# A change to a kernel

A Trainium2 kernel in raw Bass. Each change is traced through the code before it is run; then its result is given, and at the end why.

## The inputs

The reference program's inputs, by name, type and shape:

~~~text
r_dense_x: float32 [2048, 128]
ids: int32 [2048, 26]
tbl_0: float32 [1250, 128]
tbl_1: float32 [125000, 128]
tbl_2: float32 [1000, 128]
tbl_3: float32 [1000, 128]
tbl_4: float32 [12500, 128]
tbl_5: float32 [1250, 128]
tbl_6: float32 [12500, 128]
tbl_7: float32 [12500, 128]
tbl_8: float32 [1250, 128]
tbl_9: float32 [1250, 128]
tbl_10: float32 [12500, 128]
tbl_11: float32 [12500, 128]
tbl_12: float32 [1250, 128]
tbl_13: float32 [12500, 128]
tbl_14: float32 [1000, 128]
tbl_15: float32 [1000, 128]
tbl_16: float32 [12500, 128]
tbl_17: float32 [1000, 128]
tbl_18: float32 [12500, 128]
tbl_19: float32 [1250, 128]
tbl_20: float32 [1250, 128]
tbl_21: float32 [1250, 128]
tbl_22: float32 [1000, 128]
tbl_23: float32 [1000, 128]
tbl_24: float32 [1250, 128]
tbl_25: float32 [1000, 128]
W_top1: float32 [479, 512]
b_top1: float32 [512]
W_top2: float32 [512, 256]
b_top2: float32 [256]
W_top3: float32 [256, 1]
~~~

## The kernel

This version passes the check below.

~~~python
from contextlib import ExitStack
import numpy as np
import concourse.bass as bass
from concourse import mybir
F32 = mybir.dt.float32
F32R = mybir.dt.float32r
I32 = mybir.dt.int32
ALU = mybir.AluOpType
ACT = mybir.ActivationFunctionType
P = 128
D = 128
TABLES = 26
F = TABLES + 1
FPAD = 32
HID1, HID2 = 512, 256
HALF = 2 * P
KEPT = 6
CHUNKS, VROWS = 8, 125
PAIRS = KEPT // 2
GATHERED = TABLES - KEPT
TURN = 4
TURNS = GATHERED // TURN
ROWS_IN = 16 * TURN
Z_COLS = [(1, 8), (9, 6), (15, 6), (21, 6)]
Z_WIDTH = 8
GROUP = 4
BATCH = 8
BATCHES = P // GROUP // BATCH
RECTS = [(0, 2, 3, 5), (0, 5, 3, 8), (1, 0, 3, 11), (1, 3, 3, 14), (2, 0, 3, 18), (2, 3, 3, 20),
         (3, 0, 3, 24), (3, 3, 3, 26), (0, 0, 2, 2)]
RECT_AT = [sum(r[3] for r in RECTS[:n]) for n in range(len(RECTS))]
ZP_ROWS = [P, P, RECT_AT[-1], D]
ZP_CHUNKS = len(ZP_ROWS)
USES = 4 * TURNS + 2 * PAIRS
TURN_USE = [2, 8, 15, 21]
PAIR_USE = [[0, 1, 7], [13, 14, 20]]
MLP_OUTS = HID1 // P + HID2 // P + 1
def turn_use(i, r):
    return TURN_USE[r % 4] + USES * (r // 4)
def pair_use(a, p):
    return PAIR_USE[a % 2][p] + USES * (a // 2)
def bass_dlrm_tower(nc, dense_t, ids_gathered, ids_kept, gathered, kept, w1, b1, w2, b2, w3, out):
    B = ids_gathered.shape[0]
    LOOPS = B // P // 4
    with ExitStack() as ctx:
        def sb(name, shape, dt=F32):
            return ctx.enter_context(nc.sbuf_tensor(name, shape, dt))
        def pb(name, shape):
            return ctx.enter_context(nc.psum_tensor(name, shape, F32))
        def sem(name):
            return ctx.enter_context(nc.semaphore(name))
        ident = sb("ident", [P, P])
        nought, turnstile = sb("nought", [P, 1]), sb("turnstile", [P, 4])
        row_int, row_no = sb("row_int", [P, CHUNKS], I32), sb("row_no", [P, CHUNKS])
        table_hi = sb("table_hi", [VROWS, KEPT, CHUNKS, D], F32R)
        table_lo = sb("table_lo", [VROWS, KEPT, CHUNKS, D], F32R)
        ids_now = sb("ids_now", [P, 4, GATHERED], I32)
        rows = sb("rows", [P, 4, GATHERED, D])
        ids_row = sb("ids_row", [P, 2, KEPT, HALF], I32)
        hot = sb("hot", [P, 2, CHUNKS, HALF], F32R)
        stage = [sb(f"stage{i}", [P, KEPT + 1, HALF]) for i in range(2)]
        feat = [sb(f"feat{i}", [P, P, FPAD]) for i in range(2)]
        z = [sb(f"z{i}", [P, Z_WIDTH, HALF]) for i in range(2)]
        zp = [sb(f"zp{i}", [P, ZP_CHUNKS, HALF]) for i in range(2)]
        w1_sb = sb("w1_sb", [P, ZP_CHUNKS, HID1])
        w2_sb = sb("w2_sb", [P, HID1 // P, HID2])
        w3_sb = sb("w3_sb", [P, HID2 // P])
        b1_sb = sb("b1_sb", [P, HID1 // P])
        b2_sb = sb("b2_sb", [P, HID2 // P])
        hid1 = sb("hid1", [P, HID1 // P, HALF])
        hid2 = sb("hid2", [P, HID2 // P, HALF])
        y = sb("y", [1, HALF])
        ps_feat = [pb(f"ps_feat{i}", [P, 512]) for i in range(2)]
        ps_gram = [pb(f"ps_gram{i}", [P, BATCH, P]) for i in range(2)]
        ps_mlp = [pb(f"ps_mlp{i}", [P, 512]) for i in range(2)]
        constants_set = sem("constants_set")
        ident_ready = sem("ident_ready")
        row_no_ready = sem("row_no_ready")
        pads_ready = sem("pads_ready")
        weights_landed = sem("weights_landed")
        table_landed = [sem(f"table_landed{n}") for n in range(KEPT)]
        hi_ready, lo_ready = sem("hi_ready"), sem("lo_ready")
        ids_landed = [sem(f"ids_landed{r}") for r in range(4)]
        rows_landed = [[sem(f"rows_landed{r}_{n}") for n in range(TURNS)] for r in range(4)]
        passed = sem("passed")
        ids_row_landed = [sem(f"ids_row_landed{a}") for a in range(2)]
        dense_landed = [sem(f"dense_landed{a}") for a in range(2)]
        hot_built = sem("hot_built")
        hot_used = sem("hot_used")
        turned = sem("turned")
        emptied = [sem("emptied0"), sem("emptied1")]
        staged_used = sem("staged_used")
        gram_done = sem("gram_done")
        z_copied = [sem("z_copied0"), sem("z_copied1")]
        packed = [sem("packed0"), sem("packed1")]
        mlp_done = sem("mlp_done")
        mlp_copied = sem("mlp_copied")
        y_written = sem("y_written")
        y_free = sem("y_free")
        block = ctx.enter_context(nc.Block())
        PACK_IN = 16 * (len(RECTS) + 1)
        def lent(n):
            if n < 4:
                return z[n // 2][0:VROWS, 4 * (n % 2):4 * (n % 2 + 1), :].rearrange("p c d -> p (c d)")
            return rows[0:VROWS, 3, CHUNKS * (n - 4):CHUNKS * (n - 3), :].rearrange("p c d -> p (c d)")
        @block.sync
        def _(sp):
            def load_ids(at, r):
                sp.dma_start(ids_now[:, r, :], ids_gathered[bass.ds(at, P), :]).then_inc(ids_landed[r], 16)
            def load_half(at, a):
                sp.dma_start(ids_row[:, a, :, :], ids_kept[:, bass.ds(at, HALF)].partition_broadcast(P)
                             ).then_inc(ids_row_landed[a], 16)
            def load_dense(at, a):
                sp.dma_start(stage[a][:, KEPT, :], dense_t[:, bass.ds(at, HALF)]).then_inc(dense_landed[a], 16)
            def pack(i, a):
                for e in range(2):
                    sp.wait_ge(z_copied[e], BATCHES // 2 * (4 * i + 2 * a + 2))
                for (q, c, width, height), at in zip(RECTS, RECT_AT):
                    sp.dma_start(zp[a][at:at + height, 0:width, :],
                                 z[a][FPAD * q:FPAD * q + height, c:c + width, :]).then_inc(packed[a], 16)
                sp.dma_start(zp[a][:, ZP_CHUNKS - 1, :], dense_t[:, bass.ds((2 * i + a) * HALF, HALF)]
                             ).then_inc(packed[a], 16)
            def load_table(n):
                sp.dma_start(lent(n), kept[n].rearrange("(p c) d -> p (c d)", c=CHUNKS)
                             ).then_inc(table_landed[n], 16)
            load_ids(0, 0)
            for n in range(4):
                load_table(n)
            load_half(0, 0)
            for n in range(4, KEPT):
                load_table(n)
            load_ids(P, 1)
            load_dense(0, 0)
            load_half(HALF, 1)
            load_ids(2 * P, 2)
            load_dense(HALF, 1)
            load_ids(3 * P, 3)
            sp.dma_start(w1_sb[:], w1).then_inc(weights_landed, 16)
            sp.dma_start(w2_sb[:], w2.rearrange("(k p) m -> p k m", p=P)).then_inc(weights_landed, 16)
            sp.dma_start(w3_sb[:], w3).then_inc(weights_landed, 16)
            sp.dma_start(b1_sb[:], b1).then_inc(weights_landed, 16)
            sp.dma_start(b2_sb[:], b2).then_inc(y_free, 16)
            with sp.Fori(0, LOOPS - 1) as i:
                for a in range(2):
                    sp.wait_ge(hot_built, KEPT * (2 * i + a + 1))
                    load_half((2 * i + a + 2) * HALF, a)
                    for r in range(2 * a, 2 * a + 2):
                        for n in range(TURNS):
                            sp.wait_ge(rows_landed[r][n], ROWS_IN * (i + 1))
                        load_ids((4 * i + r + 4) * P, r)
                    sp.wait_ge(staged_used, 2 * (2 * i + a + 1))
                    load_dense((2 * i + a + 2) * HALF, a)
                    pack(i, a)
            pack(LOOPS - 1, 0)
            pack(LOOPS - 1, 1)
        @block.gpsimd
        def _(pool):
            def gather(i, r):
                pool.wait_ge(ids_landed[r], 16 * (i + 1))
                nc.gpsimd.tensor_tensor(turnstile[:, r:r + 1], nought[:], nought[:], ALU.add).then_inc(passed, 1)
                for n in range(TURNS):
                    for f in range(TURN * n, TURN * (n + 1)):
                        nc.gpsimd.indirect_dma_start(
                            rows[:, r, f, :], None, gathered[f],
                            bass.IndirectOffsetOnAxis(ap=ids_now[:, r, f:f + 1], axis=0),
                        ).then_inc(rows_landed[r][n], 16)
            nc.gpsimd.iota(row_int[:], [[1, CHUNKS]], base=0, channel_multiplier=CHUNKS).then_inc(row_no_ready, 1)
            pool.wait_ge(constants_set, 2)
            nc.gpsimd.affine_select(out=ident[:], in_=ident[:], compare_op=ALU.not_equal, fill=1.0, base=0,
                                    pattern=[[-1, P]], channel_multiplier=1).then_inc(ident_ready, 1)
            for r in range(4):
                if r == 3:
                    pool.wait_ge(hi_ready, KEPT)
                    pool.wait_ge(lo_ready, KEPT)
                gather(0, r)
            with pool.Fori(1, LOOPS) as i:
                for r in range(4):
                    pool.wait_ge(turned, TURNS * (4 * i + r - 3))
                    pool.wait_ge(passed, 4 * i + r)
                    gather(i, r)
        def emptied_before(use, i, bank):
            return USES // 2 * i + (use - bank + 1) // 2
        @block.tensor
        def _(pe):
            def bank_free(use, i):
                if use >= 2 or not isinstance(i, int) or i > 0:
                    pe.wait_ge(emptied[use % 2], emptied_before(use, i, use % 2))
            def turn(i, r):
                for n in range(TURNS):
                    use = turn_use(i, r) + n
                    pe.wait_ge(rows_landed[r % 4][n], ROWS_IN * (i + r // 4 + 1))
                    bank_free(use, i)
                    for k in range(TURN):
                        mm = nc.tensor.transpose(ps_feat[use % 2][:, k * P:(k + 1) * P],
                                                 rows[:, r % 4, TURN * n + k, :], ident[:])
                    mm.then_inc(turned, 1)
            def look_up(i, a, p):
                use = pair_use(a, p)
                bank_free(use, i)
                for k in range(2):
                    pe.wait_ge(hot_built, KEPT * (2 * i + a) + 2 * p + k + 1)
                    for c in range(CHUNKS):
                        for table in (table_hi, table_lo):
                            mm = nc.tensor.matmul(ps_feat[use % 2][:, k * HALF:(k + 1) * HALF],
                                                  table[:, 2 * p + k, c, :], hot[0:VROWS, k, c, :],
                                                  start=(c == 0 and table is table_hi),
                                                  stop=(c == CHUNKS - 1 and table is table_lo))
                    mm.then_inc(hot_used, 1)
            def products(i, r, ms):
                if ms[0] == 0:
                    for e in range(2):
                        pe.wait_ge(emptied[e], emptied_before(turn_use(i, r) + TURNS, i, e))
                    pe.wait_ge(staged_used, 4 * i + r + 1)
                x = feat[r % 2]
                for m in ms:
                    b = BATCHES * r + m
                    if b >= 2 or not isinstance(i, int) or i > 0:
                        pe.wait_ge(z_copied[b % 2], BATCHES * 2 * i + b // 2)
                    for c in range(BATCH):
                        s = GROUP * (BATCH * m + c)
                        mm = nc.tensor.matmul(
                            ps_gram[b % 2][:, c, 0:GROUP * F],
                            x[:, s:s + GROUP, :].rearrange("d s f -> d (s f)"),
                            x[:, s:s + GROUP, 0:F], start=True, stop=True)
                    mm.then_inc(gram_done, 1)
            def layer1(i, a, ns):
                u = MLP_OUTS * (a % 2)
                if ns[0] == 0:
                    pe.wait_ge(packed[a % 2], PACK_IN * (i + a // 2 + 1))
                for n in ns:
                    if n >= 1:
                        pe.wait_ge(mlp_copied, MLP_OUTS * (2 * i + a) + n - 1)
                    for c, height in enumerate(ZP_ROWS):
                        mm = nc.tensor.matmul(ps_mlp[(u + n) % 2][:, 0:HALF], w1_sb[0:height, c, n * P:(n + 1) * P],
                                              zp[a % 2][0:height, c, :], start=(c == 0), stop=(c == ZP_CHUNKS - 1))
                    mm.then_inc(mlp_done, 1)
            def layer2(i, a):
                u = MLP_OUTS * (a % 2) + HID1 // P
                pe.wait_ge(mlp_copied, MLP_OUTS * (2 * i + a) + HID1 // P)
                for n in range(HID2 // P):
                    for c in range(HID1 // P):
                        mm = nc.tensor.matmul(ps_mlp[(u + n) % 2][:, 0:HALF], w2_sb[:, c, n * P:(n + 1) * P],
                                              hid1[:, c, :], start=(c == 0), stop=(c == HID1 // P - 1))
                    mm.then_inc(mlp_done, 1)
            def layer3(i, a):
                u = MLP_OUTS * (a % 2) + MLP_OUTS - 1
                pe.wait_ge(mlp_copied, MLP_OUTS * (2 * i + a) + MLP_OUTS - 1)
                for c in range(HID2 // P):
                    mm = nc.tensor.matmul(ps_mlp[u % 2][0:1, 0:HALF], w3_sb[:, c:c + 1], hid2[:, c, :],
                                          start=(c == 0), stop=(c == HID2 // P - 1))
                mm.then_inc(mlp_done, 1)
            def half(i, a, before, after):
                turn(i, 2 * a + 1)
                products(i, 2 * a, [0, 1])
                if after:
                    look_up(i, a + 1, 0)
                products(i, 2 * a, [2, 3])
                if before:
                    layer1(i, a - 1, [0, 1])
                if after:
                    look_up(i, a + 1, 1)
                    turn(i, 2 * a + 2)
                if before:
                    layer1(i, a - 1, [2, 3])
                products(i, 2 * a + 1, [0, 1])
                if after:
                    look_up(i, a + 1, 2)
                if before:
                    layer2(i, a - 1)
                products(i, 2 * a + 1, [2, 3])
                if before:
                    layer3(i, a - 1)
            pe.wait_ge(ident_ready, 1)
            pe.wait_ge(hi_ready, KEPT)
            pe.wait_ge(lo_ready, KEPT)
            look_up(0, 0, 0)
            look_up(0, 0, 1)
            turn(0, 0)
            look_up(0, 0, 2)
            half(0, 0, False, True)
            pe.wait_ge(weights_landed, 16 * 4)
            with pe.Fori(0, LOOPS - 1) as i:
                half(i, 1, True, True)
                half(i, 2, True, True)
            last = LOOPS - 1
            half(last, 1, True, False)
            layer1(last, 1, [0, 1, 2, 3])
            layer2(last, 1)
            layer3(last, 1)
        def copy_products(eng, copy, ms, i, r):
            for m in ms:
                b = BATCHES * r + m
                eng.wait_ge(gram_done, BATCHES * 4 * i + b + 1)
                s = P * (r % 2) + GROUP * BATCH * m
                for j in range(GROUP):
                    for q, (g, width) in enumerate(Z_COLS):
                        at = F * j + g
                        last = copy(
                            z[r // 2 % 2][FPAD * q:FPAD * (q + 1), 0:width, s + j:s + GROUP * BATCH:GROUP],
                            ps_gram[b % 2][FPAD * j:FPAD * (j + 1), :, at:at + width].rearrange("p b c -> p c b"))
                last.then_inc(z_copied[b % 2], 1)
        @block.scalar
        def _(act):
            copy = nc.scalar.copy
            def stage_pair(i, a, p):
                use = pair_use(a, p)
                act.wait_ge(hot_used, KEPT * (2 * i + a) + 2 * p + 2)
                if a >= 2:
                    act.wait_ge(staged_used, 2 * (2 * i + a - 1))
                copy(stage[a % 2][:, 2 * p:2 * p + 2, :], ps_feat[use % 2][:].rearrange("d (f s) -> d f s", f=2)
                     ).then_inc(emptied[use % 2], 1)
            def copy_turned(i, r):
                for n in range(TURNS):
                    use = turn_use(i, r) + n
                    act.wait_ge(turned, TURNS * (4 * i + r) + n + 1)
                    copy(feat[r % 2][:, :, TURN * n:TURN * (n + 1)].rearrange("d s f -> d f s"),
                         ps_feat[use % 2][:].rearrange("d (f s) -> d f s", f=TURN)).then_inc(emptied[use % 2], 1)
            def results(i, a, layer, ns):
                hid, bias, first = [(hid1, b1_sb, 0), (hid2, b2_sb, HID1 // P)][layer - 1]
                for n in ns:
                    act.wait_ge(mlp_done, MLP_OUTS * (2 * i + a) + first + n + 1)
                    nc.scalar.activation(hid[:, n, :], ps_mlp[(MLP_OUTS * (a % 2) + first + n) % 2][:, 0:HALF],
                                         ACT.Relu, bias=bias[:, n:n + 1]).then_inc(mlp_copied, 1)
            def store_y(i, a):
                act.wait_ge(mlp_done, MLP_OUTS * (2 * i + a + 1))
                act.wait_ge(y_free, 16 * (2 * i + a + 1))
                copy(y[:], ps_mlp[(MLP_OUTS * (a % 2) + MLP_OUTS - 1) % 2][0:1, 0:HALF]).then_inc(mlp_copied, 1)
                act.wait_ge(mlp_copied, MLP_OUTS * (2 * i + a + 1))
                act.dma_start(out[bass.ds((2 * i + a) * HALF, HALF), :].rearrange("b o -> o b"), y[:]
                              ).then_inc(y_free, 16)
            def half(i, a, before, after):
                copy_turned(i, 2 * a + 1)
                copy_products(act, copy, [0], i, 2 * a)
                if after:
                    stage_pair(i, a + 1, 0)
                copy_products(act, copy, [2], i, 2 * a)
                if before:
                    results(i, a - 1, 1, [0, 1])
                if after:
                    stage_pair(i, a + 1, 1)
                    copy_turned(i, 2 * a + 2)
                if before:
                    results(i, a - 1, 1, [2, 3])
                copy_products(act, copy, [0], i, 2 * a + 1)
                if after:
                    stage_pair(i, a + 1, 2)
                if before:
                    results(i, a - 1, 2, [0, 1])
                copy_products(act, copy, [2], i, 2 * a + 1)
                if before:
                    store_y(i, a - 1)
            for n in range(KEPT):
                act.wait_ge(table_landed[n], 16)
                copy(table_hi[:, n, :, :].rearrange("p c d -> p (c d)"), lent(n)).then_inc(hi_ready, 1)
            act.wait_ge(lo_ready, KEPT)
            act.wait_ge(pads_ready, 2)
            stage_pair(0, 0, 0)
            stage_pair(0, 0, 1)
            copy_turned(0, 0)
            stage_pair(0, 0, 2)
            half(0, 0, False, True)
            act.wait_ge(weights_landed, 16 * 4)
            with act.Fori(0, LOOPS - 1) as i:
                half(i, 1, True, True)
                half(i, 2, True, True)
            last = LOOPS - 1
            half(last, 1, True, False)
            results(last, 1, 1, [0, 1, 2, 3])
            results(last, 1, 2, [0, 1])
            store_y(last, 1)
            act.wait_ge(y_free, 16 * (2 * LOOPS + 1))
        @block.vector
        def _(dve):
            copy = nc.vector.tensor_copy
            def build_pair(i, a, p):
                if p == 0:
                    dve.wait_ge(ids_row_landed[a % 2], 16 * (i + a // 2 + 1))
                for k in range(2):
                    if a > 0 or p > 0:
                        dve.wait_ge(hot_used, KEPT * (2 * i + a) + 2 * (p - 1) + k + 1)
                    for c in range(CHUNKS):
                        op = nc.vector.tensor_scalar(hot[0:VROWS, k, c, :], ids_row[0:VROWS, a % 2, 2 * p + k, :],
                                                     row_no[0:VROWS, c:c + 1], None, ALU.is_equal)
                    op.then_inc(hot_built, 1)
            def take_staged(i, r):
                h = r // 2
                for e in range(2):
                    dve.wait_ge(emptied[e], emptied_before(pair_use(h, PAIRS - 1) + 1, i, e))
                dve.wait_ge(dense_landed[h % 2], 16 * (i + h // 2 + 1))
                copy(feat[r % 2][:, :, GATHERED:F].rearrange("d s f -> d f s"),
                     stage[h % 2][:, :, P * (r % 2):P * (r % 2) + P]).then_inc(staged_used, 1)
            def half(i, a, after):
                take_staged(i, 2 * a + 1)
                if after:
                    build_pair(i, a + 1, 0)
                copy_products(dve, copy, [1], i, 2 * a)
                if after:
                    build_pair(i, a + 1, 1)
                copy_products(dve, copy, [3], i, 2 * a)
                if after:
                    build_pair(i, a + 1, 2)
                copy_products(dve, copy, [1], i, 2 * a + 1)
                if after:
                    take_staged(i, 2 * a + 2)
                copy_products(dve, copy, [3], i, 2 * a + 1)
            nc.vector.memset(ident[:], 0.0).then_inc(constants_set, 1)
            nc.vector.memset(nought[:], 0.0).then_inc(constants_set, 1)
            for x in feat:
                nc.vector.memset(x[:, :, F:FPAD], 0.0).then_inc(pads_ready, 1)
            dve.wait_ge(row_no_ready, 1)
            copy(row_no[:], row_int[:]).then_inc(row_no_ready, 1)
            for n in range(KEPT):
                dve.wait_ge(hi_ready, n + 1)
                nc.vector.tensor_tensor(table_lo[:, n, :, :].rearrange("p c d -> p (c d)"), lent(n),
                                        table_hi[:, n, :, :].rearrange("p c d -> p (c d)").bitcast(F32),
                                        ALU.subtract).then_inc(lo_ready, 1)
            dve.wait_ge(row_no_ready, 2)
            build_pair(0, 0, 0)
            build_pair(0, 0, 1)
            build_pair(0, 0, 2)
            take_staged(0, 0)
            half(0, 0, True)
            with dve.Fori(0, LOOPS - 1) as i:
                half(i, 1, True)
                half(i, 2, True)
            half(LOOPS - 1, 1, False)
def lay_out_w1(w1, order):
    w = np.zeros((P, ZP_CHUNKS, w1.shape[1]), w1.dtype)
    i, j = np.triu_indices(F, k=1)
    row = np.full((F, F), -1)
    row[i, j] = row[j, i] = np.arange(len(i))
    for (q, first, width, height), at in zip(RECTS, RECT_AT):
        for c in range(width):
            g = Z_COLS[q][0] + first + c
            n = min(g, height)
            w[at:at + n, c] = w1[row[order[:n], order[g]]]
    w[:, ZP_CHUNKS - 1] = w1[len(i):]
    return w
def kernel(**inputs):
    import concourse.bacc as bacc
    from concourse.bass_utils import run_bass_kernel_spmd
    x = {k: np.asarray(v) for k, v in inputs.items()}
    tables = [x[f"tbl_{f}"] for f in range(TABLES)]
    kept = [f for f in range(TABLES) if len(tables[f]) == CHUNKS * VROWS][:KEPT]
    gathered = [f for f in range(TABLES) if f not in kept]
    order = np.array(gathered + kept + [TABLES])
    arrays = {"in_dense_t": np.ascontiguousarray(x["r_dense_x"].T)}
    arrays["in_ids_gathered"] = np.ascontiguousarray(x["ids"][:, gathered])
    arrays["in_ids_kept"] = np.ascontiguousarray(x["ids"][:, kept].T)
    for f in range(TABLES):
        arrays[f"in_tbl_{f}"] = tables[f]
    arrays["in_w1"] = lay_out_w1(x["W_top1"], order)
    arrays["in_b1"] = np.ascontiguousarray(x["b_top1"].reshape(-1, P).T)
    arrays["in_w2"] = x["W_top2"]
    arrays["in_b2"] = np.ascontiguousarray(x["b_top2"].reshape(-1, P).T)
    arrays["in_w3"] = np.ascontiguousarray(x["W_top3"].reshape(-1, P).T)
    nc = bacc.Bacc("TRN2", target_bir_lowering=False, num_devices=1)
    aps = {k: nc.dram_tensor(k, a.shape, mybir.dt.from_np(a.dtype), kind="ExternalInput").ap()
           for k, a in arrays.items()}
    out = nc.dram_tensor("out_y", (x["ids"].shape[0], 1), F32, kind="ExternalOutput").ap()
    bass_dlrm_tower(nc, aps["in_dense_t"], aps["in_ids_gathered"], aps["in_ids_kept"],
                    [aps[f"in_tbl_{f}"] for f in gathered], [aps[f"in_tbl_{f}"] for f in kept],
                    aps["in_w1"], aps["in_b1"], aps["in_w2"], aps["in_b2"], aps["in_w3"], out)
    r = run_bass_kernel_spmd(nc, [arrays], core_ids=[0])
    return r.results[0]["out_y"]
~~~

## The check

Each version is built for the chip and then run in the instruction-level simulator with its race detector on. The run must end, and the outputs must be finite and agree with the reference within bounds. A version can fail by a data race, a semaphore race, a deadlock, NaN or inf, wrong values, a read of memory that it has not written, or a refusal by the build. The simulator fills memory that was never written with NaN and refuses most reads of bytes that still belong to an earlier tile. The race detector takes semaphore waits and drains, with what follows from them, as order. Queue order serves between TensorE's matmuls and transposes, except in the row-tile case below; on another engine it does not order a compute instruction's write after an earlier compute instruction's read, whatever the distance. It also counts as data races, when nothing orders them, two engines on one PSUM bank and 32-partition quadrant, reads included; two matmuls from different row tiles of one tiling mode into one bank and quadrant; and two Pool instructions in which different Q7 cores both read or both write the same 16 partitions, the cores being counted from each operand's start partition. A wait on an engine's compute instruction covers its earlier compute instructions. Most reads of SBUF or PSUM bytes last written under another tensor's name are refused, padding included.

## Change 1, to the kernel above

~~~diff
--- before.py
+++ after.py
@@ -32,8 +32,8 @@
 ZP_ROWS = [P, P, RECT_AT[-1], D]
 ZP_CHUNKS = len(ZP_ROWS)
 USES = 4 * TURNS + 2 * PAIRS
-TURN_USE = [2, 8, 15, 21]
-PAIR_USE = [[0, 1, 7], [13, 14, 20]]
+TURN_USE = [3, 8, 16, 21]
+PAIR_USE = [[0, 1, 2], [13, 14, 15]]
 MLP_OUTS = HID1 // P + HID2 // P + 1
 def turn_use(i, r):
     return TURN_USE[r % 4] + USES * (r // 4)
@@ -250,24 +250,24 @@
                                           start=(c == 0), stop=(c == HID2 // P - 1))
                 mm.then_inc(mlp_done, 1)
             def half(i, a, before, after):
+                turn(i, 2 * a)
+                products(i, 2 * a, [0, 1])
+                if before:
+                    layer1(i, a - 1, [0, 1])
+                products(i, 2 * a, [2, 3])
+                if before:
+                    layer1(i, a - 1, [2, 3])
                 turn(i, 2 * a + 1)
-                products(i, 2 * a, [0, 1])
                 if after:
                     look_up(i, a + 1, 0)
-                products(i, 2 * a, [2, 3])
-                if before:
-                    layer1(i, a - 1, [0, 1])
+                products(i, 2 * a + 1, [0, 1])
                 if after:
                     look_up(i, a + 1, 1)
-                    turn(i, 2 * a + 2)
-                if before:
-                    layer1(i, a - 1, [2, 3])
-                products(i, 2 * a + 1, [0, 1])
+                products(i, 2 * a + 1, [2, 3])
+                if before:
+                    layer2(i, a - 1)
                 if after:
                     look_up(i, a + 1, 2)
-                if before:
-                    layer2(i, a - 1)
-                products(i, 2 * a + 1, [2, 3])
                 if before:
                     layer3(i, a - 1)
             pe.wait_ge(ident_ready, 1)
@@ -275,7 +275,6 @@
             pe.wait_ge(lo_ready, KEPT)
             look_up(0, 0, 0)
             look_up(0, 0, 1)
-            turn(0, 0)
             look_up(0, 0, 2)
             half(0, 0, False, True)
             pe.wait_ge(weights_landed, 16 * 4)
@@ -329,24 +328,24 @@
                 act.dma_start(out[bass.ds((2 * i + a) * HALF, HALF), :].rearrange("b o -> o b"), y[:]
                               ).then_inc(y_free, 16)
             def half(i, a, before, after):
+                copy_turned(i, 2 * a)
+                copy_products(act, copy, [0], i, 2 * a)
+                if before:
+                    results(i, a - 1, 1, [0, 1])
+                copy_products(act, copy, [2], i, 2 * a)
+                if before:
+                    results(i, a - 1, 1, [2, 3])
                 copy_turned(i, 2 * a + 1)
-                copy_products(act, copy, [0], i, 2 * a)
                 if after:
                     stage_pair(i, a + 1, 0)
-                copy_products(act, copy, [2], i, 2 * a)
-                if before:
-                    results(i, a - 1, 1, [0, 1])
+                copy_products(act, copy, [0], i, 2 * a + 1)
                 if after:
                     stage_pair(i, a + 1, 1)
-                    copy_turned(i, 2 * a + 2)
-                if before:
-                    results(i, a - 1, 1, [2, 3])
-                copy_products(act, copy, [0], i, 2 * a + 1)
+                copy_products(act, copy, [2], i, 2 * a + 1)
+                if before:
+                    results(i, a - 1, 2, [0, 1])
                 if after:
                     stage_pair(i, a + 1, 2)
-                if before:
-                    results(i, a - 1, 2, [0, 1])
-                copy_products(act, copy, [2], i, 2 * a + 1)
                 if before:
                     store_y(i, a - 1)
             for n in range(KEPT):
@@ -356,7 +355,6 @@
             act.wait_ge(pads_ready, 2)
             stage_pair(0, 0, 0)
             stage_pair(0, 0, 1)
-            copy_turned(0, 0)
             stage_pair(0, 0, 2)
             half(0, 0, False, True)
             act.wait_ge(weights_landed, 16 * 4)
@@ -390,18 +388,17 @@
                 copy(feat[r % 2][:, :, GATHERED:F].rearrange("d s f -> d f s"),
                      stage[h % 2][:, :, P * (r % 2):P * (r % 2) + P]).then_inc(staged_used, 1)
             def half(i, a, after):
+                take_staged(i, 2 * a)
+                copy_products(dve, copy, [1], i, 2 * a)
+                if after:
+                    build_pair(i, a + 1, 0)
+                copy_products(dve, copy, [3], i, 2 * a)
                 take_staged(i, 2 * a + 1)
                 if after:
-                    build_pair(i, a + 1, 0)
-                copy_products(dve, copy, [1], i, 2 * a)
-                if after:
                     build_pair(i, a + 1, 1)
-                copy_products(dve, copy, [3], i, 2 * a)
+                copy_products(dve, copy, [1], i, 2 * a + 1)
                 if after:
                     build_pair(i, a + 1, 2)
-                copy_products(dve, copy, [1], i, 2 * a + 1)
-                if after:
-                    take_staged(i, 2 * a + 2)
                 copy_products(dve, copy, [3], i, 2 * a + 1)
             nc.vector.memset(ident[:], 0.0).then_inc(constants_set, 1)
             nc.vector.memset(nought[:], 0.0).then_inc(constants_set, 1)
@@ -418,7 +415,6 @@
             build_pair(0, 0, 0)
             build_pair(0, 0, 1)
             build_pair(0, 0, 2)
-            take_staged(0, 0)
             half(0, 0, True)
             with dve.Fori(0, LOOPS - 1) as i:
                 half(i, 1, True)
~~~

### Trace

1. The diff, in order.
 - Constants: TURN_USE becomes [3, 8, 16, 21] and PAIR_USE [[0, 1, 2], [13, 14, 15]]. These number the uses of the two ps_feat banks and feed `emptied` waits.
 - PE `half`: turn(2a) moves in, layer1 goes between the products of block 2a, and all three look_ups move to the second part. This touches ps_feat, ps_gram, ps_mlp, `turned`, `hot_used`, `mlp_done`.
 - PE prologue: turn(0, 0) goes.
 - ACT `half` and prologue: the same reordering of copy_turned, stage_pair and results.
 - DVE `half` and prologue: take_staged(2a) moves to the start of the half, take_staged(2a+1) to the middle, and the builds shift later.
 - No tensor, shape or operand is new.

2. Does the numbering match PE issue order? USES = 26. The prologue issues look_ups as 0, 1, 2. half(0,0) gives turn 0 = 3..7, turn 1 = 8..12, look_ups 13, 14, 15. half(i,1) gives 16..20, 21..25, then pair_use(2, p) = 26, 27, 28. half(i,2) gives 29..33, 34..38, 39..41. half(i+1,1) begins at 16 + 26 = 42. There is no gap or repeat. ACT copies in the sequence 0, 1, 2, 3..7, 8..12, 13, 14, 15, which is the same.

3. Bank waits. emptied_before(use, i, bank) = 13i + (use - bank + 1)//2. Use 2 waits emptied[0] >= 1 (use 0). Use 3 waits emptied[1] >= 1 (use 1). Use 13 waits emptied[1] >= 6 (1, 3, 5, 7, 9, 11). Use 16 waits emptied[0] >= 8 (0..14 even). Use 29 waits emptied[1] >= 14 (1..27 odd). Each is exactly the earlier uses of that bank. products(0, 0) waits up to use 8: bank 0 >= 4, bank 1 >= 4, which is uses 0..7.

4. take_staged: does it see all three staged pairs? For h = 0 it waits emptied[0] >= 2 and emptied[1] >= 1 (uses 0, 2 and 1). For h = 1, use bound 16 gives 8 and 8, all of 0..15. For h = 2 the bound is 29: 15 and 14. All three pairs are in stage before the read, and dense_landed covers the last plane.

5. Can feat be overwritten under a reader? copy_turned(2a) waits on `turned` from transposes that PE issues after products(2a-2) and products(2a-1). Matmuls complete in program order, as the Trainium skill's TensorE page states, so those reads are over. take_staged(2a) on DVE follows copy_products [3] of block 2a-1, whose gram_done wait covers blocks 2a-1 and 2a-2. take_staged(2a+1) writes feat[1], last read by block 2a-1, already covered. The two writers of one feat touch columns 0:20 and 20:27, with pads at 27:32 set before.

6. Can stage be overwritten under DVE? stage_pair(i, a+1, p) waits staged_used >= 2(2i+a), meaning both takes of the half two before the one being staged. For a+1 = 2, i = 0 that is 2: takes 0 and 1, which read stage[0]. a+1 = 1 is called only in half(0,0), with stage[1] new. SP's load_dense waits 2(2i+a+1), the same takes.

7. hot slots: build p=0 waits for pair 2 of the half before, k by k; p=1 waits for pair 0; p=2 for pair 1. For the second half the values are 5, 6, then 7, 8, then 9, 10. PE increments hot_used in that order.

8. Cycle search over a middle half.
 - PE: turn 2a, products [0,1], layer1 [0,1], products [2,3], layer1 [2,3], turn 2a+1, look 0, products [0,1], look 1, products [2,3], layer2, look 2, layer3.
 - ACT: turned copies, m0, results 0-1, m2, results 2-3, turned copies, stage 0, m0, stage 1, m2, layer-2 results, stage 2, store_y.
 - DVE: take 2a, m1, build 0, m3, take 2a+1, build 1, m1, build 2, m3.
 Products m2 needs ACT m0, which is past; m3 needs DVE m1, past. Look 0 needs build 0, which needs the former look 2. The second products need take 2a+1, after m3 of 2a. Build 1 needs look 0, issued before products [0,1]. Look 1 needs build 1, with no later item in front. m3 needs DVE m1, before build 2; build 2 needs look 1, which PE has passed. Look 2 needs build 2 and look 0's use emptied by stage 0. Layer3 needs layer-2 results, which ACT reaches before stage 2. Stage 2 needs look 2. The next half's take waits on stage 2, reachable. No cycle.

9. Does the earlier layer1 wait close a loop through SP? layer1 in half h+1 needs pack(h). SP before it waits hot_built 6(h+1), built in half h-1 (the prologue for h = 0); rows of half h; staged_used 2(h+1); z_copied 4(h+1). All belong to half h or earlier. Load requests for half h+1 were issued one SP trip before. Pool's gathers need turns of four blocks earlier. No loop.

10. z and zp reuse. z[h%2] is rewritten in half h after gram_done; PE had by then run layer1(h-2) in half h-1, which waited for the full packed count, so those DMAs have read z. pack(h) writes zp[h%2] after z_copied of half h, thus after layer1(h-2). First trip: lent z reads end before lo_ready = 6, which PE waits for before any gram.

11. ps_mlp: running index 7h. Layer1 n=0 takes the bank of index 7h-2, whose copy layer3 of the former half awaited. n=1 waits mlp_copied >= 7h, the store_y copy. Layer2 waits 7h+4, both banks free. Layer3 waits 7h+6. ACT's copy order is layer 1, layer 2, y, as before. hid1 is rewritten only after mlp_done of a layer1 issued after the old layer2.

12. b2_sb signals y_free, while layer-2 results read it before the y_free wait. Is its position altered? Its first reader still follows mlp_done, layer1's packed wait, and pack DMAs issued after the b2 load on SP. The Trainium skill denies that queue order alone completes DMAs in order, but the edges are the same before and after the diff.

13. Last half: half(last,1) has after = False on all engines; DVE passes False too. Counts: 1 + 2(LOOPS-1) + 1 = 2·LOOPS halves, and final layers use a = 1. Loop and epilogue agree. ps_gram: m0 of block r waits z_copied[0] >= 8i + 2r, all former copies, with ACT alone on bank pair 0 and DVE on 1.

14. Weighing: nothing found breaks. The riskiest new access is take_staged(2a) writing feat[0] and reading stage at the start of a half. It is closed by the `emptied` bound of pair_use(h, PAIRS - 1) + 1 and by the preceding gram_done wait. A pass is forecast.

Verdict before the run: it passes the check (chance of passing: 93 in 100).

### Result

The version passed the check.

## Why change 1 passed

A near version deadlocked:

~~~text
DeadlockException: Deadlock detected!
simulate(): machine quiescent with 37 timeline(s) still parked — deadlock:
  core 0 I-1906: parked on SemWait { wait: SyncWait { sync_type: semaphore, id: 146, ant_name: Some("emptied1"), wait_mode: sem_ge_imm, wait_value: Some(50), wait_reg: None }, receive_overhead_ns: 29 }
  core 0 I-223: parked on SemWait { wait: SyncWait { sync_type: semaphore, id: 149, ant_name: Some("z_copied0"), wait_mode: sem_ge_imm, wait_value: Some(32), wait_reg: None }, receive_overhead_ns: 0 }
[cut]
~~~

From that version to this one (the hunks that bear on the fault; 2 others are left out):

~~~diff
--- before.py
+++ after.py
@@ -33,11 +33,11 @@
 ZP_CHUNKS = len(ZP_ROWS)
 USES = 4 * TURNS + 2 * PAIRS
-TURN_USE = [3, 9, 16, 22]
-PAIR_USE = [[-5, 1, 2], [8, 14, 15]]
+TURN_USE = [3, 8, 16, 21]
+PAIR_USE = [[0, 1, 2], [13, 14, 15]]
 MLP_OUTS = HID1 // P + HID2 // P + 1
 def turn_use(i, r):
     return TURN_USE[r % 4] + USES * (r // 4)
 def pair_use(a, p):
-    return 0 if (a, p) == (0, 0) else PAIR_USE[a % 2][p] + USES * (a // 2)
+    return PAIR_USE[a % 2][p] + USES * (a // 2)
 def bass_dlrm_tower(nc, dense_t, ids_gathered, ids_kept, gathered, kept, w1, b1, w2, b2, w3, out):
     B = ids_gathered.shape[0]
@@ -252,6 +252,4 @@
             def half(i, a, before, after):
                 turn(i, 2 * a)
-                if after:
-                    look_up(i, a + 1, 0)
                 products(i, 2 * a, [0, 1])
                 if before:
@@ -262,11 +260,14 @@
                 turn(i, 2 * a + 1)
                 if after:
+                    look_up(i, a + 1, 0)
+                products(i, 2 * a + 1, [0, 1])
+                if after:
                     look_up(i, a + 1, 1)
-                products(i, 2 * a + 1, [0, 1])
+                products(i, 2 * a + 1, [2, 3])
+                if before:
+                    layer2(i, a - 1)
                 if after:
                     look_up(i, a + 1, 2)
-                products(i, 2 * a + 1, [2, 3])
-                if before:
-                    layer2(i, a - 1)
+                if before:
                     layer3(i, a - 1)
             pe.wait_ge(ident_ready, 1)
@@ -329,6 +330,4 @@
             def half(i, a, before, after):
                 copy_turned(i, 2 * a)
-                if after:
-                    stage_pair(i, a + 1, 0)
                 copy_products(act, copy, [0], i, 2 * a)
                 if before:
~~~

The easiest place to break is the last half. There `after` is False, so its look-ups are not issued and never raise `emptied`. `emptied_before` counts every lower use number, whether or not it ran; the code decides this.

In the passing version, `half(last, 1)` makes uses 16 to 20 and 21 to 25. The skipped look-ups are `pair_use(2, p)` = 26, 27, 28, above everything it waits for. `TURN_USE = [3, 8, 16, 21]`, with the look-ups placed after `turn(i, 2 * a + 1)`, keeps this right. Use 23 waits `emptied1` >= 13·3 + 11 = 50. The 39 earlier increments plus odd uses 17, 19 and 21, and the eight up to 15, make 50.

The near version put `look_up(i, a + 1, 0)` between the two turns, as use -5 + 26 = 21, and numbered the second turn from 22. In the last half use 21 is skipped, so only 49 odd-use increments can come before use 23, which also waits for 50. The message shows that wait on `emptied1`. I-1906 is likely PE's `bank_free` there. I-223, `z_copied0` >= 32, is likely SP's `pack(LOOPS - 1, 1)`: 2·(12 + 2 + 2) = 32, which gives `LOOPS - 1` = 3.

The trace in hindsight. The forecast was right. Steps 2 and 3 carry it: they list half(i,1) as 16..20, 21..25 with the look-ups from 26, and recount the bank waits correctly. Step 13 notes that `after` is False in the last half but never asks whether the skipped look-ups leave a hole in the numbering, which is the near version's fault.

Step 9: "Load requests for half h+1 were issued one SP trip before" is false for odd h. For h = 1, half 2 is loaded at i = 0, a = 0, in the same trip as `pack(0, 1)`; it is one `a` pass before.

The result settles the cycle search of steps 8 and 9 for the simulator. It does not settle step 12's `b2_sb` doubt on a chip (not run).

To carry over. When uses of a shared bank are numbered by constants and waits count all lower numbers, run the last trip with its skipped calls and check that no skipped number lies below a use that still waits.
